# A change to a kernel

A Trainium2 kernel in raw Bass. Each change is traced through the code before it is run; then its result is given, and at the end why.

## The inputs

The reference program's inputs, by name, type and shape:

~~~text
x: float32 [12500, 128]
src: int32 [412500]
dst: int32 [412500]
edge_attr_64: float32 [412500, 64]
L0_gnn_W_in: float32 [128, 128]
L0_gnn_b_in: float32 [128]
L0_gnn_W_out: float32 [128, 128]
L0_gnn_b_out: float32 [128]
L0_gnn_w_ih: float32 [384, 256]
L0_gnn_w_hh: float32 [384, 128]
L0_gnn_b_ih: float32 [384]
L0_gnn_b_hh: float32 [384]
L1_gnn_W1: float32 [320, 128]
L1_gnn_b1: float32 [128]
L1_gnn_W2: float32 [128, 128]
L1_gnn_b2: float32 [128]
L1_gnn_Wa: float32 [64, 1]
L1_gnn_ba: float32 [1]
~~~

## The kernel

This version passes the check below. Parts that the changes do not touch are left out, as marked.

~~~python
import concourse.bass as bass
from concourse import mybir
import numpy as np
F32 = mybir.dt.float32
I32 = mybir.dt.int32
BF16 = mybir.dt.bfloat16
ALU = mybir.AluOpType
ACT = mybir.ActivationFunctionType
AXX = mybir.AxisListType.X
P = 128
N, D, E, BOND = 12500, 128, 412500, 64
NB = -(-N // P)
# ... lines 13 to 16 left out
TP = 125
# ... lines 18 to 20 left out
HALF = RING // 2
# ... lines 22 to 52 left out
PT = 10
# ... lines 54 to 80 left out
        self.engine, self.sem, self.base, self.turn, self.per, self.n = engine, sem, 0, 0, 0, 0
# ... lines 82 to 95 left out
    def wait(self, mark=None):
# ... lines 97 to 104 left out
class Core:
    def __init__(self, nc, ins, out):
# ... lines 107 to 110 left out
        self.iota = self.consts[:, 0:P]
# ... lines 112 to 116 left out
        self.before = sb("before", [P, P], BF16)
        self.after = sb("after", [P, P], BF16)
# ... lines 119 to 138 left out
        self.ba = sb("ba", [P, 1])
        self.sum_out = self.p3_flat[:, 0:(NB + 1) * (D + 1)].rearrange("p (b d) -> p b d", d=D + 1)
        self.spare = self.p3_flat[:, (NB + 1) * (D + 1):(NB + 1) * XW]
        self.bank = [nc.alloc_psum_tensor(f"bank{n}", [P, 512], F32) for n in range(8)]
        self.iota_p = self.bank[7][:, 0:P]
# ... lines 144 to 162 left out
        self.s_w = nc.alloc_semaphore("weights_in")
# ... lines 164 to 166 left out
    def sem(self, name):
        self.stage_sems.append(self.nc.alloc_semaphore(name))
        return self.stage_sems[-1]
# ... lines 170 to 177 left out
def load_constants_and_count(c):
# ... lines 179 to 188 left out
    after = scratch[:, 7000:7000 + TT // 2].bitcast(BF16)
# ... lines 190 to 197 left out
    cross, counts = c.bank[0][0:CG * HU, 0:CG * HV], c.bank[1][0:HU, 0:HV]
# ... lines 199 to 203 left out
    with nc.Block() as block:
# ... lines 205 to 223 left out
        def _(act):
            act.dma_start(c.consts[:, :], ins["consts"]).then_inc(s_const, 16)
            for n, name, width, part in ((W_IN, "W_in", D, P), (W_OUT, "W_out", D, P), (W_IH1, "w_ih1", 3 * D, P),
                                         (W_IH2, "w_ih2", 3 * D, P), (W_HH, "w_hh", 3 * D, P), (W_1A, "W1a", D, P),
                                         (W_1B, "W1b", D, P), (W_2, "W2", D, P), (W_1C, "W1c", D, BOND)):
                act.dma_start(c.weight(n, width, part), ins[name]).then_inc(c.s_w, 16)
            act.dma_start(c.w[0:BOND, W_A * D:W_A * D + 1], ins["Wa"]).then_inc(c.s_w, 16)
            for n, name, width in ((B_IH, "b_ih", 3 * D), (B_HH, "b_hh", 3 * D), (B_1, "b1", D)):
                act.dma_start(c.rows[0:1, n * D:n * D + width], ins[name]).then_inc(c.s_w, 16)
            act.dma_start(c.b2[:, :], ins["b2"].to_broadcast([P, D])).then_inc(c.s_w, 16)
            act.dma_start(c.ba[:, :], ins["ba"].to_broadcast([P, 1])).then_inc(c.s_w, 16)
            act.wait_ge(s_pads, 1)
            for edges in c.edges:
                act.dma_start(edges[SIDE:SIDE + QUADROWS, :].rearrange("(p k) r -> p k r", k=QW),
                             blank.unsqueeze(1).to_broadcast([P, QW, REC])).then_inc(s_out, 16)
# ... lines 239 to 254 left out
        def _(dve):
# ... lines 256 to 265 left out
            nc.vector.tensor_copy(c.iota_b[:, :], c.iota).then_inc(s_z, 1)
            dve.wait_ge(s_ids[1], 32)
            with dve.Fori(0, HSTEPS // 2) as i:
                step.loop(i, 4)
                for n in range(2):
# ... lines 271 to 274 left out
                    for dig, hot, width in ((digits[0], us[n], HU), (digits[1], vs[n], HV)):
                        nc.vector.tensor_tensor(
                            hot, dig.unsqueeze(2).to_broadcast([TP, HC, width]),
                            c.iota[0:TP, 0:width].unsqueeze(1).to_broadcast([TP, HC, width]),
                            ALU.is_equal).then_inc(s_dig, 1)
# ... lines 280 to 289 left out
            nc.vector.tensor_copy(c.flag[:, 0:1], c.bank[2][0:1, 0:1]).then_inc(s_cs, 1)
            nc.vector.tensor_scalar(c.flag[:, 1:2], c.bank[2][0:1, 0:1], 1.0, float(E + P), ALU.min, ALU.mult).then_inc(s_cs, 1)
            dve.wait_ge(s_cs, 3)
        @block.tensor
        def _(pe):
            pe.sem_inc(s_cnt, 1)
            pe.wait_ge(s_z, 8)
            nc.tensor.matmul(cross, zero16[:, 0:1].to_broadcast([TP, CG * HU]),
                             zero16[:, 0:1].to_broadcast([TP, CG * HV]), start=True, stop=False)
# ... lines 299 to 306 left out
            nc.tensor.matmul(cross, zero16[:, 0:1].to_broadcast([TP, CG * HU]),
                             zero16[:, 0:1].to_broadcast([TP, CG * HV]), start=False, stop=True).then_inc(s_cntd, 1)
# ... lines 309 to 314 left out
            nc.tensor.matmul(c.bank[2][0:1, 0:1], viol, c.ones_f[0:TP, 0:1], start=True, stop=True).then_inc(s_flag, 1)
def make_slot_tables(c, jobs, label, scratch):
# ... lines 317 to 325 left out
    with nc.Block() as block:
        @block.sync
        def _(sp):
            for k, (row, slotno, tables, col, limit, shift_by) in enumerate(jobs):
# ... lines 330 to 332 left out
                sp.dma_start(cnt, c.cnt_dram[row:row + 1, :].to_broadcast([P, BK])).then_inc(s_in, 16)
# ... lines 334 to 341 left out
        def _(dve):
            step = Chain(dve, s_step)
            step.link(nc.vector.memset(zero, 0.0))
            for k, (row, slotno, tables, col, limit, shift_by) in enumerate(jobs):
# ... lines 346 to 358 left out
                step.link(nc.vector.tensor_tensor(grid, upto.unsqueeze(1).to_broadcast([P, sg, BK]),
                                                  slotno.unsqueeze(2).to_broadcast([P, sg, BK]), ALU.is_le))
                step.link(nc.vector.reduce_sum(past, grid, AXX))
                step.link(nc.vector.tensor_tensor(grid, grid, tmp.unsqueeze(1).to_broadcast([P, sg, BK]), ALU.mult))
# ... lines 363 to 377 left out
def sort_by_dst(c):
    nc = c.nc
    s_step, s_h, s_rank, s_pos = c.sem("sort_steps"), c.sem("sort_hot"), c.sem("sort_ranks"), c.sem("sort_positions")
    s_run, s_go, s_bond = c.sem("sort_run_in"), c.sem("sort_go"), c.sem("sort_bonds_in")
    s_sc, s_bsc = c.sems("sort_scattered", PT), c.sems("sort_bonds_scattered", PT)
    pairs = c.pairs()
    pair = c.small[0:TP, 0:2 * PT].bitcast(I32).rearrange("p (k b) -> p k b", k=PT)
# ... lines 385 to 389 left out
    ranks, totals = c.bank[0][0:TP, 0:NB], c.bank[1][0:TP, 0:NB]
# ... lines 391 to 395 left out
    with nc.Block() as block:
        @block.sync
        def _(sp):
            sp.dma_start(run, c.run_dram[0:1, 0:NB].to_broadcast([TP, NB])).then_inc(s_run, 16)
            sp.wait_ge(s_run, 16)
        @block.vector
        def _(dve):
            unsorted = nc.vector.value_load(c.flag[0:1, 0:1], min_val=0, max_val=E)
            with dve.If(unsorted > 0):
                step = Chain(dve, s_step)
                dve.wait_ge(s_run, 16)
                with dve.Fori(0, TU) as i:
# ... lines 408 to 411 left out
                    step.link(nc.vector.tensor_copy(pair, pairs[:, bass.ds(i * PT, PT), :]))
                    for k in range(PT):
                        step.link(nc.vector.tensor_scalar(hi_i, pair[:, k, 1:2], 7, None, ALU.logical_shift_right))
                        step.link(nc.vector.tensor_copy(hi, hi_i))
                        nc.vector.tensor_scalar(hot, c.iota_b[0:TP, 0:NB], hi, None, ALU.is_equal).then_inc(s_h, 1)
# ... lines 417 to 434 left out
        def _(pool):
            unsorted = nc.gpsimd.value_load(c.flag[0:1, 0:1], min_val=0, max_val=E)
            with pool.If(unsorted > 0):
                with pool.Fori(0, TU) as i:
                    for k in range(PT):
                        pool.wait_ge(s_bsc[k], 16 * i)
                    pool.sem_inc(s_go, 1)
                    pool.dma_start(bond, bonds[:, bass.ds(i * (PT * BOND), PT * BOND)]).then_inc(s_bond, 16)
                    pool.wait_ge(s_bond, 16 * i + 16)
                    for k in range(PT):
                        pool.wait_ge(s_pos, i * PT + k + 1)
                        pool.sem_inc(s_go, 1)
                        pool.indirect_dma_start(
                            out=c.ids_d, out_offset=bass.IndirectOffsetOnAxis(ap=pos[:, k:k + 1], axis=0),
                            in_=pair[:, k, :], in_offset=None).then_inc(s_sc[k], 16)
# ... lines 450 to 460 left out
def list_ids_by_slot(c):
# ... lines 462 to 472 left out
    turned = [[c.bank[2 * k + n][:, 0:W] for n in range(2)] for k in range(2)]
    runs = c.ids_d
    grouped = lambda ap: ap.rearrange("p (g k) -> p g k", k=HALF)
    with nc.Block() as block:
        @block.sync
        def _(sp):
            with nc.allow_non_contiguous_dma(reason="one start per partition"):
                sp.dma_start(starts, c.d_tables[0].rearrange("o (s p) -> p (o s)", p=P)).then_inc(s_tab, 16)
            sp.dma_start(blocks, c.d_tables[2].to_broadcast([P, SCOLS])).then_inc(s_tab, 16)
# ... lines 482 to 544 left out
def sum_in_first(c):
    nc = c.nc
    s_tab, s_ready, s_zero, s_go = c.sem("p_tables"), c.sem("p_iota"), c.sem("p_zeroed"), c.sem("p_go")
    s_ids, s_g = c.sems("p_ids_in", LOOK), c.sems("p_gathered", DEEP)
    s_hot, s_digits, s_agg, s_acc = c.sem("p_hot"), c.sem("p_digit_hot"), c.sem("p_summed"), c.sem("p_added")
    s_digits_read, s_counted, s_cross = c.sem("p_digits_read"), c.sem("p_counted"), c.sem("p_cross_copied")
    s_cnt, s_out = c.sem("p_counts"), c.sem("p_counts_out")
    s_x = c.sem("p_x_in")
# ... lines 553 to 568 left out
    cross = [c.bank[4 + s][0:HALF * HU, 0:HALF * HV] for s in range(2)]
    counts = c.bank[6][0:HU, 0:2 * HV]
    with nc.Block() as block:
# ... lines 572 to 595 left out
        def _(dve):
            nc.vector.tensor_copy(c.iota_p, c.iota).then_inc(s_ready, 1)
            nc.vector.memset(gath[:, :, D:W], 1.0).then_inc(s_zero, 1)
            nc.vector.memset(c.p3_x[:, NB - 1:NB + 1, :], 0.0).then_inc(s_zero, 1)
            dve.wait_ge(s_zero, 2)
            dve.wait_ge(s_ready, 1)
            def mark(i, g, ahead=0):
# ... lines 603 to 605 left out
                nc.vector.tensor_tensor(hot[g % 2], local.unsqueeze(2).to_broadcast([P, HALF, P]),
                                        c.iota_p.unsqueeze(1).to_broadcast([P, HALF, P]), ALU.is_equal).then_inc(s_hot, 1)
                dve.wait_ge(s_digits_read, u + 1)
                for hot_d, plane, width in ((his[g % 2], SRC_HI, HU), (los[g % 2], SRC_LO, HV)):
                    for s in range(2):
                        digit = ids[g][:, plane + 4 * s, :].bitcast(I32)
                        nc.vector.tensor_tensor(hot_d[:, s, :, :], digit.unsqueeze(2).to_broadcast([P, HALF, width]),
                                                c.iota_p[:, 0:width].unsqueeze(1).to_broadcast([P, HALF, width]),
                                                ALU.is_equal).then_inc(s_digits, 1)
            def turn(i):
                for g in range(LOOK):
# ... lines 617 to 619 left out
                    for k in range(HALF):
                        r, cols = k // 2, slice(k % 2 * W, (k % 2 + 1) * W)
                        if k % 2 == 0:
                            dve.wait_ge(s_agg, u * PAIRS + (GRPS * PAIRS + r + 1))
                        to = c.acc[:, bass.ds(blocks[k], 1), :].rearrange("p o d -> p (o d)")
                        dve.wait_ge(s_acc, u * HALF + (k + 2 * BANKS))
                        nc.vector.tensor_tensor(to, c.bank[r % BANKS][:, cols], to, ALU.add).then_inc(s_acc, 1)
# ... lines 627 to 638 left out
        def _(act):
            act.wait_ge(s_zero, 2)
            act.dma_start(c.p3_x[:, 0:NB - 1, :], c.ins["x"][0:(NB - 1) * P, :].rearrange("(b p) d -> p b d", p=P)).then_inc(s_x, 16)
            act.dma_start(c.p3_x[0:LAST, NB - 1, :], c.ins["x"][(NB - 1) * P:N, :]).then_inc(s_x, 16)
# ... lines 643 to 650 left out
            act.wait_ge(s_x, 32)
            act.wait_ge(c.s_xpad, 16)
        @block.gpsimd
        def _(pool):
            pool.wait_ge(s_zero, 2)
            with pool.Fori(0, TURNS_P) as i:
                for g in range(LOOK):
                    u = i * LOOK + g
                    pool.wait_ge(s_ids[g], 32 * i + 32)
                    pool.wait_ge(s_agg, u * PAIRS + PAIRS)
                    pool.sem_inc(s_go, 1)
# ... lines 662 to 668 left out
        def _(pe):
            pe.sem_inc(s_digits_read, 2)
            pe.sem_inc(s_agg, GRPS * PAIRS)
            pe.sem_inc(s_acc, 2 * BANKS)
            pe.wait_ge(s_zero, 2)
            def count(u, g):
                pe.wait_ge(s_digits, u * 4 + 4)
                for s in range(2):
                    last = nc.tensor.matmul(cross[s], his[g % 2][:, s, :, :].rearrange("p k d -> p (k d)"),
                                            los[g % 2][:, s, :, :].rearrange("p k d -> p (k d)"),
                                            start=False, stop=False, skip_group_check=True)
                last.then_inc(s_digits_read, 1)
            def blank(start):
                for s in range(2):
                    last = nc.tensor.matmul(cross[s], c.zeros_b[:, 0:1].to_broadcast([P, HALF * HU]),
                                            c.zeros_b[:, 0:1].to_broadcast([P, HALF * HV]),
                                            start=start, stop=not start, skip_group_check=True)
                return last
            blank(True)
            with pe.Fori(0, TURNS_P) as i:
                for g in range(LOOK):
                    u = i * LOOK + g
                    count(u, g)
                    pe.wait_ge(s_hot, u + 1)
                    for r in range(PAIRS):
                        pe.wait_ge(s_acc, u * HALF + (2 * r + 2))
                        for k in range(2 * r, 2 * r + 2):
                            at = g % GRPS * HALF + k
                            pe.wait_ge(s_g[at], 32 * i + 16 * (g // GRPS + 1))
                            last = nc.tensor.matmul(c.bank[r % BANKS][:, k % 2 * W:(k % 2 + 1) * W], hot[g % 2][:, k, :],
                                                    gath[:, at, :], start=True, stop=True)
                        last.then_inc(s_agg, 1)
            blank(False).then_inc(s_counted, 1)
            pe.wait_ge(s_cross, 2)
            for s in range(2):
                for t in range(HALF):
                    last = nc.tensor.matmul(counts[:, s * HV:(s + 1) * HV], c.ident[0:HALF * HU, t * HU:(t + 1) * HU],
                                            cross_s[s][:, t * HV:(t + 1) * HV], start=(t == 0), stop=(t == HALF - 1),
                                            skip_group_check=True)
            last.then_inc(s_counted, 1)
def sort_records(c):
    nc = c.nc
    s_tab, s_run, s_first, s_go = c.sem("r_tables"), c.sem("r_run_in"), c.sem("r_first"), c.sem("r_go")
    s_ids, s_bond, s_sc = c.sems("r_ids_in", GRPS), c.sems("r_bonds_in", DEEP), c.sems("r_scattered", DEEP)
    s_hot, s_t, s_tc = c.sem("r_hot"), c.sem("r_turned"), c.sem("r_turned_copied")
    s_rank, s_read, s_x, s_xv, s_pos = (c.sem("r_ranks"), c.sem("r_ranks_read"), c.sem("r_x_done"),
# ... lines 715 to 733 left out
    ranks = c.bank[0][:, 0:QUAD * BK1].rearrange("p (k b) -> p k b", k=QUAD)
    turned = [c.bank[1 + n][:, 0:QUAD * P // 2].bitcast(BF16).rearrange("p (k b) -> p k b", k=QUAD) for n in range(2)]
    found = [c.bank[3 + n][:, :].rearrange("p (k d) -> p k d", k=QUAD) for n in range(2)]
    with nc.Block() as block:
        @block.sync
        def _(sp):
# ... lines 740 to 748 left out
            sp.dma_start(c.blk_s[:, 0:Q_COLS], c.q_tables[2].to_broadcast([P, Q_COLS])).then_inc(s_tab, 16)
# ... lines 750 to 777 left out
        def _(dve):
            nc.vector.memset(rec[:, :, REC - 1], 1.0).then_inc(s_first, 1)
            dve.wait_ge(s_first, 1)
            def decode(i, g, ahead=0):
# ... lines 782 to 784 left out
                nc.vector.tensor_tensor(hot[g % 2], ids[g][:, 0, :].unsqueeze(2).to_broadcast([P, HALF, P]),
                                        c.iota_p.unsqueeze(1).to_broadcast([P, HALF, P]), ALU.is_equal).then_inc(s_hot, 1)
                nc.vector.tensor_tensor(hist[g % 2], ids[g][:, 1, :].bitcast(I32).unsqueeze(2).to_broadcast([P, HALF, BK1]),
                                        c.iota_p[:, 0:BK1].unsqueeze(1).to_broadcast([P, HALF, BK1]),
                                        ALU.is_equal).then_inc(s_hot, 1)
# ... lines 790 to 807 left out
        def _(pe):
            pe.sem_inc(s_xv, 4)
            pe.wait_ge(s_run, 32)
            def count(weights, j, q):
                hot_src = hist[q // 2 % 2][:, QUAD * q % HALF + j, :]
                return nc.tensor.matmul(ranks[:, j, :], weights[:, :], hot_src, start=False, stop=False,
                                        skip_group_check=True)
            def add_total(first, last, j, q):
                hot_src = hist[q // 2 % 2][:, QUAD * q % HALF + j, :]
                return nc.tensor.matmul(ranks[:, first:last, :], c.ones[:, :],
                                        hot_src.unsqueeze(1).to_broadcast([P, last - first, BK1]),
                                        start=False, stop=False, skip_group_check=True)
            def turn_hot(i, q):
                pe.wait_ge(s_hot, i * QUADS + (2 * (q // 2) + 1))
# ... lines 822 to 825 left out
            def rank(i, q):
                pe.wait_ge(s_hot, i * QUADS + (2 * (q // 2) + 2))
# ... lines 828 to 838 left out
            def find(i, q):
                blocks = slot_values(c, mybir.EngineType.PE, D_BLOCKS, i * DEEP + QUAD * q, QUAD)
                pe.wait_ge(s_tc, i * QUADS + (q + 3))
                pe.wait_ge(s_xv, i * (2 * QUADS) + 2 * (q + 1))
                for j in range(QUAD):
                    x = c.p3_x[:, bass.ds(blocks[j], 1), :].rearrange("p o d -> p (o d)")
                    last = nc.tensor.matmul(found[q % 2][:, j, :], hot_t[q % 2][:, j, :], x, start=True, stop=True,
                                            skip_group_check=True)
                last.then_inc(s_x, 1)
            pe.sem_inc(s_tc, 2)
            turn_hot(0, 0)
            for s in range(2):
                nc.tensor.matmul(ranks, c.ones_f[0:1, :], run[:, s, :].unsqueeze(1).to_broadcast([1, QUAD, BK1]),
                                 start=True, stop=False, skip_group_check=True)
                with pe.Fori(s * (TURNS_R // 2), (s + 1) * (TURNS_R // 2)) as i:
                    for q in range(QUADS):
                        rank(i, q)
                        turn_hot(i + (q + 1) // QUADS, (q + 1) % QUADS)
                        find(i, q)
                        catch_up(i, q)
        @block.scalar
        def _(act):
# ... lines 861 to 864 left out
            with act.Fori(0, TURNS_R) as i:
                for q in range(QUADS):
# ... lines 867 to 870 left out
                    act.wait_ge(s_hot, i * QUADS + (2 * (q // 2) + 2))
                    both = rec[:, ks, 0:2 * IDS].rearrange("p k (h w) -> p k h w", h=2)[:, :, :, 0:2]
                    nc.scalar.copy(both, ids[q // 2][:, 2:4, QUAD * q % HALF:QUAD * q % HALF + QUAD]
                                   .rearrange("p j k -> p k j").unsqueeze(2).to_broadcast([P, QUAD, 2, 2])).then_inc(s_xv, 1)
                    act.wait_ge(s_x, i * QUADS + (q + 1))
                    nc.scalar.copy(rec[:, ks, XS:XS + D], found[q % 2]).then_inc(s_xv, 1)
        @block.gpsimd
        def _(pool):
            pool.wait_ge(s_first, 1)
            for s in range(2):
                with pool.Fori(s * (TURNS_R // 2), (s + 1) * (TURNS_R // 2)) as i:
                    for q in range(QUADS):
                        pool.wait_ge(s_pos, i * QUADS + (q + 1))
                        pool.wait_ge(s_xv, i * (2 * QUADS) + (2 * q + 6))
                        pool.sem_inc(s_go, 1)
# ... lines 886 to 891 left out
def sum_rest(c):
    nc = c.nc
    s_zero, s_step, s_go = c.sem("s_zeroed"), c.sem("s_steps"), c.sem("s_go")
# ... lines 895 to 910 left out
    in_bank = [c.bank[n] for n in range(IN_BANKS)]
    out_bank = [c.bank[IN_BANKS + n][:, 0:W] for n in range(QPS)]
    with nc.Block() as block:
# ... lines 914 to 940 left out
        def _(dve):
            step = Chain(dve, s_step)
            nc.vector.memset(gath[:, :, D:W], 1.0).then_inc(s_zero, 1)
            nc.vector.memset(c.sum_out, 0.0).then_inc(s_zero, 1)
            dve.wait_ge(s_zero, 2)
            def prepare_in(i, g, ahead=0):
                a, b = g % 2 * HALF, (g % 2 + 1) * HALF
                dve.wait_ge(s_ids[g], 16 * i + (16 * ahead + 16))
                nc.vector.tensor_tensor(hot_in[:, a:b, :], ids[g][:, 1, :].unsqueeze(2).to_broadcast([P, HALF, P]),
                                        c.iota_p.unsqueeze(1).to_broadcast([P, HALF, P]), ALU.is_equal).then_inc(s_hot_in, 1)
            def prepare_out(i, g, h, ahead=0):
# ... lines 952 to 954 left out
                step.link(nc.vector.tensor_tensor(
                    lo.rearrange("p (j k) -> p j k", k=QW), win[:, g % 2 * QPS + a:g % 2 * QPS + b, :, 0],
                    c.blk_s[:, bass.ds(i * (LOOK * QPS) + ((g + LOOK * ahead) * QPS + a), b - a)]
                    .unsqueeze(2).to_broadcast([P, b - a, QW]), ALU.subtract))
                nc.vector.tensor_tensor(hot_out[:, a * QW:b * QW, :], lo.unsqueeze(2).to_broadcast([P, (b - a) * QW, P]),
                                        c.iota_p.unsqueeze(1).to_broadcast([P, (b - a) * QW, P]),
                                        ALU.is_equal).then_inc(s_hot_out, 1)
# ... lines 962 to 997 left out
        def _(pool):
            pool.wait_ge(s_zero, 2)
            with pool.Fori(0, QSTEPS // LOOK) as i:
                for g in range(LOOK):
                    pool.wait_ge(s_ids[g], 16 * i + 16)
                    pool.wait_ge(s_agg_in, i * (LOOK * PAIRS) + PAIRS * (g + 1))
                    pool.sem_inc(s_go, 1)
# ... lines 1005 to 1011 left out
        def _(pe):
# ... lines 1013 to 1016 left out
            pe.wait_ge(s_zero, 2)
# ... lines 1018 to 1048 left out
def node_update(c):
    nc, ins = c.nc, c.ins
    s_go, s_tab = c.sem("go3"), c.sem("n_tables")
    s_in, s_step, s_t, s_tc = c.sems("n_in", XSLOTS), c.sem("n_steps"), c.sem("n_transposed"), c.sem("n_copied")
    s_zero, s_col, s_fold, s_folded = c.sem("n_zeroed"), c.sem("n_bias_in"), c.sem("n_folds"), c.sem("n_folds_copied")
# ... lines 1054 to 1072 left out
    bias, rest = place(4 * D, 3), place(4 * D, 3)
# ... lines 1074 to 1093 left out
    turned, gates, cand = c.bank[0:2], c.bank[2:4], c.bank[4:6]
# ... lines 1095 to 1097 left out
    with nc.Block() as block:
        @block.sync
        def _(sp):
            sp.wait_ge(s_zero, 4)
# ... lines 1102 to 1108 left out
            sp.dma_start(c.blk_s[:, :], c.s_tables[2].to_broadcast([P, S_COLS])).then_inc(s_tab, 16)
# ... lines 1110 to 1140 left out
        def _(dve):
            step = Chain(dve, s_step)
            nc.vector.memset(col_in, 0.0).then_inc(s_zero, 1)
            nc.vector.memset(col_out, 0.0).then_inc(s_zero, 1)
            nc.vector.memset(third, 0.0).then_inc(s_zero, 1)
            dve.wait_ge(s_zero, 3)
            nc.vector.memset(third[:, 2:3], 1.0).then_inc(s_zero, 1)
            nc.vector.memset(has, 1.0).then_inc(s_zero, 1)
            step.mark(nc.vector.tensor_scalar(rc_in, c.acc[:, :, D], 1.0, None, ALU.max))
            step.mark(nc.vector.tensor_scalar(rc_out, c.sum_out[:, :, D], 1.0, None, ALU.max))
            dve.wait_ge(s_zero, 5)
            for k, sums in enumerate((c.acc, c.sum_out)):
                nc.vector.tensor_scalar(has[:, :, :, k], sums[:, :, D:W].to_broadcast([P, NB + 1, 3]), 1.0, None,
# ... lines 1154 to 1158 left out
            nc.vector.tensor_copy(c.weight(W_IH1, 3 * D), c.bank[0][:, 0:3 * D]).then_inc(s_folded, 1)
            nc.vector.tensor_copy(c.weight(W_IH2, 3 * D), c.bank[1][:, 0:3 * D]).then_inc(s_folded, 1)
            step.mark(nc.vector.tensor_copy(bias[:, 0:3 * D], c.bank[2][0:3, 0:3 * D]))
            step.link(nc.vector.tensor_copy(bias[:, 3 * D:4 * D], c.bank[3][0:3, 0:D]))
            nc.vector.tensor_copy(piece[0], bias).then_inc(s_bias, 1)
            nc.vector.tensor_copy(b1_piece[0], row(B_1)).then_inc(s_bias, 1)
            dve.wait_ge(s_bias, 2)
            step.mark(nc.vector.tensor_tensor(rest, bias, piece[0], ALU.subtract))
# ... lines 1167 to 1173 left out
            def gru(i, j):
# ... lines 1175 to 1184 left out
                dve.sem_inc(s_go, 1)
                step.link(nc.vector.bn_stats(st, y))
                dve.sem_inc(s_go, 1)
# ... lines 1188 to 1213 left out
        def _(pe):
            pe.wait_ge(c.s_w, 15 * 16)
            pe.wait_ge(s_zero, 4)
            pe.wait_ge(s_col, 32)
            nc.tensor.matmul(c.bank[0][:, 0:3 * D], c.weight(W_IN), c.weight(W_IH1, 3 * D), start=True, stop=True)
            nc.tensor.matmul(c.bank[1][:, 0:3 * D], c.weight(W_OUT), c.weight(W_IH2, 3 * D), start=True, stop=True)
            nc.tensor.matmul(c.bank[2][:, 0:3 * D], col_in, c.weight(W_IH1, 3 * D), start=True, stop=False,
                             skip_group_check=True)
            nc.tensor.matmul(c.bank[2][:, 0:3 * D], col_out, c.weight(W_IH2, 3 * D), start=False, stop=False,
                             skip_group_check=True)
            nc.tensor.matmul(c.bank[2][:, 0:2 * D], third, row(B_HH, 2 * D), start=False, stop=False,
                             skip_group_check=True)
            nc.tensor.matmul(c.bank[2][:, 0:3 * D], third, row(B_IH, 3 * D), start=False, stop=True,
                             skip_group_check=True)
            nc.tensor.matmul(c.bank[3][:, 0:D], third, row(B_HH + 2), start=True, stop=True).then_inc(s_fold, 1)
# ... lines 1229 to 1246 left out
            def gate(i, j):
# ... lines 1248 to 1251 left out
                nc.tensor.matmul(gates[n][:, 0:3 * D], in_t, c.weight(W_IH1, 3 * D), start=True, stop=False,
                                 skip_group_check=True)
                nc.tensor.matmul(gates[n][:, 0:3 * D], out_t, c.weight(W_IH2, 3 * D), start=False, stop=False,
                                 skip_group_check=True)
                nc.tensor.matmul(gates[n][:, 0:2 * D], x_t, c.weight(W_HH, 2 * D), start=False, stop=False,
                                 skip_group_check=True)
                nc.tensor.matmul(gates[n][:, 0:3 * D], has_t[n], rows9[:, 0:3 * D], start=False, stop=True,
                                 skip_group_check=True)
# ... lines 1260 to 1277 left out
            def products(g):
                pe.wait_ge(s_htc, g + 1)
                if g >= 2:
                    pe.wait_ge(s_high, g - 1)
                    pe.wait_ge(s_q, g - 1)
                to_p, to_q = c.bank[2 + g % 2], c.bank[4 + g % 2]
                nc.tensor.matmul(by_block(to_p, g), c.ones[0:3, :], b1_rows.unsqueeze(1).to_broadcast([3, len(blocks(g)), D]),
                                 start=True, stop=False, skip_group_check=True)
                for k in range(len(blocks(g))):
                    cols = slice(k * D, (k + 1) * D)
                    nc.tensor.matmul(to_p[:, cols], hT[g % 2][:, cols], c.weight(W_1A), start=False,
                                     stop=(k == len(blocks(g)) - 1), skip_group_check=True)
                    last = nc.tensor.matmul(to_q[:, cols], hT[g % 2][:, cols], c.weight(W_1B), start=True, stop=True,
                                            skip_group_check=True)
                last.then_inc(s_pq, 1)
            transpose(0)
            for g in range(G):
                if g + 1 < G:
                    transpose(g + 1)
                products(g)
        @block.scalar
        def _(act):
            def scale(b, n):
                act.wait_ge(s_t, b + 1)
                for to, sums, rc in ((m_in[n], c.acc, rc_in), (m_out[n], c.sum_out, rc_out)):
                    nc.scalar.activation(to, flat(sums[:, bass.ds(b, 1), 0:D]), ACT.Copy,
# ... lines 1304 to 1315 left out
            def gate(i, j, ahead):
                n, b = j % 2, i * TURN + j
                if ahead > 0:
                    copy(b + 1, 1 - n)
                if ahead > 1:
                    scale(b + 2, n)
                act.wait_ge(s_gate, b + 3)
                nc.scalar.activation(rz[n], gates[n][:, 0:2 * D], ACT.Sigmoid).then_inc(s_sig, 1)
                act.wait_ge(s_pre, b + 3)
                nc.scalar.activation(t3, t2, ACT.Tanh).then_inc(s_tanh, 1)
            with act.Fori(0, TURNS_N - 1) as i:
                for j in range(TURN):
                    gate(i, j, 2)
            for j in range(TURN):
                gate(TURNS_N - 1, j, TURN - 1 - j)
            act.wait_ge(s_var, NB + 2)
            nc.scalar.activation(rstd, rstd, ACT.Sqrt).then_inc(s_std, 1)
            def copy_h(g):
                act.wait_ge(s_ht, g + 1)
                if g >= 2:
                    act.wait_ge(s_pq, g - 1)
                nc.scalar.copy(hT[g % 2][:, 0:size(g)], turned[g % 2][:, 0:size(g)]).then_inc(s_htc, 1)
            def take_products(g):
                act.wait_ge(s_pq, g + 1)
                nc.scalar.copy(those(c.p3_x, g), by_block(c.bank[2 + g % 2], g)).then_inc(s_high, 1)
                if g >= 2:
                    act.wait_ge(s_qout[g % 2], 16 * (g // 2))
                nc.scalar.copy(q[g % 2][:, 0:size(g)], c.bank[4 + g % 2][:, 0:size(g)]).then_inc(s_q, 1)
            copy_h(0)
            for g in range(G):
                if g + 1 < G:
                    copy_h(g + 1)
                take_products(g)
def messages(c):
    nc, ins = c.nc, c.ins
    OCTS, PAIR, BANKS_M = 4, 2 * BOND, ((0, 3), (3, 6), (6, HALF))
    s_zero, s_wide, s_ld, s_g = c.sem("m_zeroed"), c.sem("m_wide_in"), c.sems("m_loaded", OCTS), c.sems("m_gathered", OCTS)
    s_idx, s_lo, s_hot, s_t, s_tc = (c.sem("m_index"), c.sem("m_local"), c.sem("m_onehot"), c.sem("m_transposed"),
                                     c.sem("m_t_copied"))
    s_x, s_pre, s_w, s_msg, s_agg, s_acc = (c.sem("m_pre_done"), c.sem("m_pre_added"), c.sem("m_weights"), c.sem("m_msg"),
                                            c.sem("m_sum_done"), c.sem("m_added"))
    s_go = c.sem("m_go")
    EW, TURNS_M = HEAD + BOND, S_TURNS * RING // (OCTS * HALF)
    ALL = 16 * HALF
    beyond = c.p3_flat[:, (NB + 1) * D:(NB + 1) * XW]
    gath = [beyond[:, g * HALF * D:(g + 1) * HALF * D].rearrange("p (k d) -> p k d", d=D) for g in range(OCTS)]
    top = OCTS * HALF * D
    msg = [beyond[:, top + n * HALF * (D + 1):top + (n + 1) * HALF * (D + 1)].rearrange("p (k d) -> p k d", d=D + 1)
           for n in range(2)]
    assert top + 2 * HALF * (D + 1) <= (NB + 1) * (XW - D)
    edge = [c.part(g * HALF * EW, HALF * EW).rearrange("p (k r) -> p k r", r=2 * EW) for g in range(OCTS)]
    top = OCTS * HALF * EW
    onehot = [c.part(top + g * HALF * P, HALF * P).rearrange("p (k d) -> p k d", d=P) for g in range(OCTS)]
    top += OCTS * HALF * P
    hot_t = [c.part(top + n * HALF * P, HALF * P).rearrange("p (k d) -> p k d", d=P) for n in range(2)]
    top += 2 * HALF * P
    bond_t = [c.part(top + n * HALF // 2 * P, HALF // 2 * P).rearrange("p (k d) -> p k d", d=P) for n in range(2)]
    top += HALF * P
    wide = c.part(top, 2 * D)
    wide_a = c.part(top + 2 * D, 2)
    assert top + 2 * D + 2 <= RINGW
    lo = [c.small[:, 8 * g:8 * g + 8] for g in range(OCTS)]
# ... lines 1378 to 1384 stand in the diff
        def _(sp):
            sp.wait_ge(s_zero, 4)
            for n in range(2):
                sp.dma_start(wide[n * BOND:(n + 1) * BOND, n * D:(n + 1) * D], ins["W1c"]).then_inc(s_wide, 16)
                with nc.allow_non_contiguous_dma(reason="one value per partition"):
                    sp.dma_start(wide_a[n * BOND:(n + 1) * BOND, n:n + 1], ins["Wa"]).then_inc(s_wide, 16)
            for edges, first, last in ((c.edges[0], 0, A_TURNS // 2), (c.edges[1], A_TURNS // 2, TURNS_M + 1)):
                with sp.Fori(first, last) as i:
                    for g in range(OCTS):
                        m = i * OCTS + g
                        starts = slot_values(c, mybir.EngineType.SP, S_STARTS, m * HALF, HALF)
                        sp.wait_ge(s_t, m + (T_0 - OCTS + 1))
                        for k in range(HALF):
                            first_w = k % 2 * HEAD
                            sp.dma_start(edge[g][:, k // 2, k % 2 * EW:(k % 2 + 1) * EW],
                                         edges[bass.ds(starts[k], P), first_w:first_w + EW]).then_inc(s_ld[g], 16)
            for g in range(OCTS):
                sp.wait_ge(s_ld[g], ALL * (TURNS_M + 1))
        @block.vector
        def _(dve):
            nc.vector.memset(c.acc[:, :, :], 0.0).then_inc(s_zero, 1)
            nc.vector.memset(c.p3_x[:, NB, :], 0.0).then_inc(s_zero, 1)
            nc.vector.memset(wide, 0.0).then_inc(s_zero, 1)
            nc.vector.memset(wide_a, 0.0).then_inc(s_zero, 1)
            dve.wait_ge(s_zero, 4)
            def ids_of(g, n):
                return edge[g][:, :, n:2 * EW:2 * EW - HEAD]
            def find(i, g, ahead=0):
                dve.wait_ge(s_ld[g], ALL * i + ALL * (ahead + 1))
                nc.vector.tensor_scalar(gidx[g].rearrange("p (k h) -> p k h", h=2), ids_of(g, 1), float(N - 1), None,
                                        ALU.min).then_inc(s_idx, 1)
                local = lo[g].rearrange("p (k h) -> p k h", h=2)
                block = c.blk_s[:, bass.ds(i * (OCTS * HALF) + (ahead * OCTS + g) * HALF, HALF)]
                nc.vector.tensor_tensor(local, ids_of(g, 0), block.rearrange("p (k h) -> p k h", h=2),
                                        ALU.subtract).then_inc(s_lo, 1)
# ... lines 1420 to 1426 stand in the diff
                    dve.wait_ge(s_g[g], ALL * i + ALL * (ahead + 1))
                    rows = gath[g][:, QUAD * q:QUAD * (q + 1), :]
                    nc.vector.tensor_tensor(rows, x_bank[q][:, :].rearrange("p (k d) -> p k d", d=D), rows,
                                            ALU.add).then_inc(s_pre, 1)
            def add_sums(i, g):
                blocks = slot_values(c, mybir.EngineType.DVE, S_BLOCKS, i * (OCTS * HALF) + g * HALF, HALF)
                for r, (a, b) in enumerate(BANKS_M):
                    dve.wait_ge(s_agg, i * (3 * OCTS) + (AGG_0 + 3 * g + r + 1))
                    for k in range(a, b):
                        dst = c.acc[:, bass.ds(blocks[k], 1), :].rearrange("p o d -> p (o d)")
# ... lines 1437 to 1452 stand in the diff
        def _(pool):
            def gather(i, g):
                pool.wait_ge(s_idx, i * OCTS + (g + 1))
                pool.wait_ge(s_msg, i * (OCTS * HALF) + (MSG_0 - OCTS * HALF + HALF * (g + 1)))
                pool.wait_ge(s_x, i * (2 * OCTS) + (X_0 - 2 + 2 * g))
                pool.sem_inc(s_go, 1)
                for k in range(HALF):
                    pool.indirect_dma_start(
                        out=gath[g][:, k, :], out_offset=None, in_=c.q_dram,
                        in_offset=bass.IndirectOffsetOnAxis(ap=gidx[g][:, k:k + 1], axis=0),
                    ).then_inc(s_g[g], 16)
            with pool.Fori(0, TURNS_M) as i:
                for g in range(OCTS):
                    gather(i, g)
            gather(TURNS_M, 0)
        @block.tensor
        def _(pe):
            for sem, first in ((s_x, X_0), (s_t, T_0), (s_tc, TC_0), (s_pre, PRE_0), (s_w, W_0), (s_msg, MSG_0),
                               (s_agg, AGG_0), (s_acc, ACC_0)):
                pe.sem_inc(sem, first)
            pe.wait_ge(s_zero, 4)
            pe.wait_ge(s_wide, 64)
            def transposes(i, g, ahead=0):
                m = ahead * OCTS + g
                pe.wait_ge(s_hot, i * OCTS + (m + 1))
                pe.wait_ge(s_tc, i * (2 * OCTS) + (TC_0 + 2 * m))
                pe.wait_ge(s_ld[g], ALL * i + ALL * (ahead + 1))
                for k in range(HALF):
                    hot = onehot[g][:, k, :].bitcast(BF16).rearrange("p (d h) -> p d h", h=2)[:, :, 1]
                    nc.tensor.transpose(t_bank[:, k, :], hot, c.ident_b[:, :])
                for k in range(HALF // 2):
                    last = nc.tensor.transpose(b_bank[:, k, :], edge[g][:, k, HEAD:HEAD + 2 * BOND], c.ident)
                last.then_inc(s_t, 1)
            def products(i, g, ahead=0):
                m, n = ahead * OCTS + g, g % 2
                pe.wait_ge(s_tc, i * (2 * OCTS) + (TC_0 + 2 * m + 2))
                pe.wait_ge(s_w, i * OCTS + (W_0 + m))
                for q in range(2):
                    blocks = slot_values(c, mybir.EngineType.PE, S_BLOCKS, i * (OCTS * HALF) + (m * HALF + QUAD * q), QUAD)
                    pe.wait_ge(s_pre, i * (2 * OCTS) + (PRE_0 + 2 * m - 1 + q))
                    for r in range(2):
                        pair = 2 * q + r
                        nc.tensor.matmul(w_bank[:, 2 * pair:2 * pair + 2], bond_t[n][:, pair, :], wide_a, start=True,
                                         stop=True, skip_group_check=True)
                        nc.tensor.matmul(x_bank[q][:, r * 2 * D:(r + 1) * 2 * D], bond_t[n][:, pair, :], wide,
                                         start=True, stop=False, skip_group_check=True)
                        for j in range(2 * r, 2 * r + 2):
                            p = c.p3_x[:, bass.ds(blocks[j], 1), :].rearrange("p o d -> p (o d)")
                            last = nc.tensor.matmul(x_bank[q][:, j * D:(j + 1) * D], hot_t[n][:, QUAD * q + j, :], p,
                                                    start=False, stop=True, skip_group_check=True)
                    last.then_inc(s_x, 1)
            def sum_up(i, g):
                for r, (a, b) in enumerate(BANKS_M):
                    pe.wait_ge(s_acc, i * (OCTS * HALF) + (ACC_0 - HALF + g * HALF + b))
                    pe.wait_ge(s_msg, i * (OCTS * HALF) + (MSG_0 + g * HALF + b))
                    for k in range(a, b):
                        last = nc.tensor.matmul(sums[r][:, (k - a) * (D + 1):(k - a + 1) * (D + 1)], onehot[g][:, k, :],
                                                msg[g % 2][:, k, :], start=True, stop=True, skip_group_check=True)
                    last.then_inc(s_agg, 1)
            transposes(0, 0)
            transposes(0, 1)
# ... lines 1514 to 1521 stand in the diff
            def copies(i, g, ahead=0):
                m, n = ahead * OCTS + g, g % 2
                act.wait_ge(s_t, i * OCTS + (T_0 + m + 1))
                act.wait_ge(s_x, i * (2 * OCTS) + (X_0 - 2 + 2 * m))
                nc.scalar.copy(hot_t[n], t_bank).then_inc(s_tc, 1)
                nc.scalar.copy(bond_t[n], b_bank).then_inc(s_tc, 1)
            def message(i, g):
                n = g % 2
                act.wait_ge(s_agg, i * (3 * OCTS) + (AGG_0 - 3 + 3 * g))
                act.wait_ge(s_x, i * (2 * OCTS) + (X_0 + 2 * g + 2))
                nc.scalar.activation(msg[n][:, :, D], w_bank, ACT.Sigmoid, bias=c.ba[:, :]).then_inc(s_w, 1)
                act.wait_ge(s_w, i * OCTS + (W_0 + g + 1))
                for q in range(2):
                    act.wait_ge(s_pre, i * (2 * OCTS) + (PRE_0 + 2 * g + q + 1))
                    for k in range(QUAD * q, QUAD * (q + 1)):
                        nc.scalar.activation(msg[n][:, k, 0:D], gath[g][:, k, :], ACT.Relu,
                                             scale=msg[n][:, k, D:D + 1]).then_inc(s_msg, 1)
            copies(0, 0)
            copies(0, 1)
            with act.Fori(0, TURNS_M) as i:
                for g in range(OCTS):
                    message(i, g)
                    copies(i, (g + 2) % OCTS, (g + 2) // OCTS)
def finish(c):
    nc = c.nc
    FOUR, CHUNK = 4, 5
    GROUPS_F = -(-NB // FOUR)
    CHUNKS = GROUPS_F // CHUNK
    assert CHUNKS * CHUNK == GROUPS_F
    HB = 14
    s_h, s_t, s_tc, s_m = c.sems("f_h_in", NB // HB), c.sem("f_turned"), c.sem("f_turned_copied"), c.sem("f_products")
    s_a, s_y, s_st, s_ag = c.sem("f_added"), c.sem("f_y"), c.sem("f_stats"), c.sem("f_moments")
    s_var, s_std, s_rec, s_nm = c.sem("f_var"), c.sem("f_std"), c.sem("f_rstd"), c.sem("f_shift")
    s_o, s_out = c.sem("f_norm"), c.sem("f_out")
    y = c.p3_flat[:, 0:NB * D].rearrange("p (b d) -> p b d", d=D)
    sums_t = [c.part(n * FOUR * P, FOUR * P) for n in range(2)]
    top = 2 * FOUR * P
    stats = [c.part(top + n * 32, 6 * FOUR).rearrange("p (j k) -> p j k", k=6) for n in range(2)]
    top += 64
    mv = c.part(top, 2 * NB).rearrange("p (b k) -> p b k", k=2)
    rstd, shift = c.part(top + 2 * NB, NB), c.part(top + 3 * NB, NB)
    turned, product = c.bank[0:2], c.bank[2:6]
    blocks = lambda g: range(FOUR * g, min(FOUR * (g + 1), NB))
    upto = lambda g: min(FOUR * (g + 1), NB)
    chunk = lambda k: slice(FOUR * CHUNK * k, min(FOUR * CHUNK * (k + 1), NB))
    with nc.Block() as block:
        @block.sync
        def _(sp):
            for k in range(NB // HB):
                sp.dma_start(y[:, k * HB:(k + 1) * HB, :],
                             c.h_dram[k * HB * P:(k + 1) * HB * P, :].rearrange("(b p) d -> p b d", p=P)).then_inc(s_h[k], 16)
            for k in range(CHUNKS):
                b = chunk(k)
                sp.wait_ge(s_o, b.stop)
                whole = min(b.stop, NB - 1)
                sp.dma_start(c.out[b.start * P:whole * P, :].rearrange("(b p) d -> p b d", p=P),
                             y[:, b.start:whole, :]).then_inc(s_out, 16)
            sp.dma_start(c.out[(NB - 1) * P:N, :], y[0:LAST, NB - 1, :]).then_inc(s_out, 16)
            sp.wait_ge(s_out, 16 * (CHUNKS + 1))
        @block.tensor
        def _(pe):
            def transposes(g):
# ... lines 1584 to 1590 left out
            for g in range(GROUPS_F):
# ... lines 1592 to 1594 left out
                for j, b in enumerate(blocks(g)):
                    last = nc.tensor.matmul(product[g % 4][:, j * D:(j + 1) * D], sums_t[g % 2][:, j * P:(j + 1) * P],
                                            c.weight(W_2), start=True, stop=True, skip_group_check=True)
# ... lines 1598 to 1601 left out
        def _(act):
            def normalise(g):
                k = g // CHUNK
                act.wait_ge(s_nm, k + 1)
                for b in blocks(g):
                    nc.scalar.activation(y[:, b, :], y[:, b, :], ACT.Identity, scale=rstd[:, b:b + 1],
                                         bias=shift[:, b:b + 1]).then_inc(s_o, 1)
# ... lines 1609 to 1688 left out
def kernel(x, src, dst, edge_attr_64, L0_gnn_W_in, L0_gnn_b_in, L0_gnn_W_out, L0_gnn_b_out, L0_gnn_w_ih,
# ... lines 1690 to 1699 left out
    arrays = {
# ... lines 1701 to 1705 left out
        "b2": a(L1_gnn_b2)[None], "ba": a(L1_gnn_ba)[None],
# ... lines 1707 to 1715 left out
~~~

## The check

Each version is built for the chip and then run in the instruction-level simulator with its race detector on. The run must end, and the outputs must be finite and agree with the reference within bounds. A version can fail by a data race, a semaphore race, a deadlock, NaN or inf, wrong values, a read of memory that it has not written, or a refusal by the build. The simulator fills memory that was never written with NaN and refuses most reads of bytes that still belong to an earlier tile. The race detector takes semaphore waits and drains, with what follows from them, as order. Queue order serves between TensorE's matmuls and transposes, except in the row-tile case below; on another engine it does not order a compute instruction's write after an earlier compute instruction's read, whatever the distance. It also counts as data races, when nothing orders them, two engines on one PSUM bank and 32-partition quadrant, reads included; two matmuls from different row tiles of one tiling mode into one bank and quadrant; and two Pool instructions in which different Q7 cores both read or both write the same 16 partitions, the cores being counted from each operand's start partition. A wait on an engine's compute instruction covers its earlier compute instructions. Most reads of SBUF or PSUM bytes last written under another tensor's name are refused, padding included.

## Change 1, to the kernel above

~~~diff
--- before.py
+++ after.py
@@ -1378,7 +1378,8 @@
     gidx = [c.small[:, 64 + 8 * g:72 + 8 * g].bitcast(I32) for g in range(OCTS)]
     t_bank = c.bank[0][:, :].bitcast(BF16).rearrange("p (k d) -> p k d", d=P)
     b_bank = c.bank[1][:, :].rearrange("p (k d) -> p k d", d=P)
-    x_bank, w_bank, sums = c.bank[2:4], c.bank[4][:, 0:HALF], c.bank[5:8]
+    x_bank, w_bank = c.bank[2:4], c.bank[4][:, 0:HALF]
+    sums = [c.bank[5][:, :], c.bank[6][:, :], c.bank[7][:, P:4 * P]]
     X_0, T_0, TC_0, PRE_0, W_0, MSG_0, AGG_0, ACC_0 = 4, OCTS, 2, 2, 1, OCTS * HALF, 6, HALF
     with nc.Block() as block:
         @block.sync
@@ -1420,7 +1421,7 @@
             def mark_src(i, g, ahead=0):
                 dve.wait_ge(s_lo, i * OCTS + (ahead * OCTS + g + 1))
                 nc.vector.tensor_tensor(onehot[g], lo[g].unsqueeze(2).to_broadcast([P, HALF, P]),
-                                        c.iota.unsqueeze(1).to_broadcast([P, HALF, P]), ALU.is_equal).then_inc(s_hot, 1)
+                                        c.iota_p.unsqueeze(1).to_broadcast([P, HALF, P]), ALU.is_equal).then_inc(s_hot, 1)
             def add_gathered(i, g, ahead=0):
                 for q in range(2):
                     dve.wait_ge(s_x, i * (2 * OCTS) + (X_0 + 2 * (ahead * OCTS + g) + q + 1))
@@ -1437,16 +1438,16 @@
                         dve.wait_ge(s_acc, i * (OCTS * HALF) + (ACC_0 + g * HALF + k))
                         nc.vector.tensor_tensor(dst, sums[r][:, (k - a) * (D + 1):(k - a + 1) * (D + 1)], dst,
                                                 ALU.add).then_inc(s_acc, 1)
+            for g in range(4):
+                find(0, g)
             for g in range(3):
-                find(0, g)
-            for g in range(2):
                 mark_src(0, g)
             add_gathered(0, 0)
             with dve.Fori(0, TURNS_M) as i:
                 for g in range(OCTS):
-                    mark_src(i, (g + 2) % OCTS, (g + 2) // OCTS)
-                    find(i, (g + 3) % OCTS, (g + 3) // OCTS)
                     add_gathered(i, (g + 1) % OCTS, (g + 1) // OCTS)
+                    mark_src(i, (g + 3) % OCTS, (g + 3) // OCTS)
+                    find(i, g, 1)
                     add_sums(i, g)
             dve.wait_ge(s_acc, ACC_0 + S_TURNS * RING)
         @block.gpsimd
@@ -1514,8 +1515,8 @@
             products(0, 0)
             with pe.Fori(0, TURNS_M) as i:
                 for g in range(OCTS):
+                    products(i, (g + 1) % OCTS, (g + 1) // OCTS)
                     transposes(i, (g + 2) % OCTS, (g + 2) // OCTS)
-                    products(i, (g + 1) % OCTS, (g + 1) // OCTS)
                     sum_up(i, g)
         @block.scalar
         def _(act):
~~~

### Trace

1. The diff, hunk by hunk.
 - `sums`: r = 0 and 1 keep banks 5 and 6; r = 2 becomes columns 128 to 511 of bank 7.
 - `mark_src`: the compared row moves from SBUF `c.iota` to `c.iota_p`, bank 7 columns 0 to 127.
 - DVE prologue: finds 0..3 instead of 0..2, marks 0..2 instead of 0..1.
 - DVE loop: add_gathered(g+1), mark_src(g+3), find(g+4), add_sums(g).
 - PE loop: products(g+1) now precedes transposes(g+2); sum_up(g) stays last.

2. Widths. `BANKS_M` gives r = 2 slots 6 and 7, so 2 * 129 = 258 columns, within 384. They occupy 128..385 of bank 7 and do not touch columns 0..127. `start=True` there clears bits and not data, by the Trainium skill's PSUM page, so the iota bytes survive these matmuls.

3. Operand legality. `mark_src` has `lo[g]` in SBUF and `c.iota_p` in PSUM: one PSUM tensor input, which VectorE may take. The output is in SBUF. `add_sums` also has one PSUM input. Legal.

4. Who writes `c.iota_p`? `nc.vector.tensor_copy(c.iota_p, c.iota)` in `sum_in_first`, under the same bank 7 tensor. Printed node_update lines name banks 0 to 5; many of its lines are left out, so later use of bank 7 there cannot be excluded. Nothing printed overwrites it.

5. Are the reordered finds safe? mark_src at m = g+3 waits `s_lo` for m+1 finds. At g=0 that is 4, met by the prologue; at g=1, 5, met by find(0, 0, 1) in trip 0. find(m=g+4) waits for `ALL` * (i+2) on `s_ld[g]`. SP loads edge m only after `s_t` reaches m+1 = T_0+g+1, meaning transposes(g), which waited for mark g. So the `lo[g]` overwrite follows mark g's read. `gidx[g]` was read by gather g, and add_gathered(g) waited on `s_g`. The last find is m = 4*TURNS_M+3, and SP loads that far. Its `blk_s` slice ends at 32*TURNS_M+32; S_COLS is not printed, though SP and `S_STARTS` reach the same m.

6. Is `onehot` reuse safe? mark g+3 writes the slot of g-1. add_sums(g-1) waited for all three `s_agg` increments of g-1, so sum_up(g-1) has finished, with the transposes before it on PE. Safe.

7. Can it deadlock? PE at g=0: products(1) needs `s_tc` 6 (copies 0 and 1), `s_w` 2 (message 0's sigmoid, needing `s_x` 6 from products(0)) and `s_pre` up to 4 from prologue add_gathered(0). All can come. DVE add_gathered(1) needs products(1) and gather(1), which needs `s_x` 4. transposes(2) needs `s_hot` 3, from the prologue. sum_up(0) needs `s_msg` 40 and `s_acc` up to 16, reachable. A middle trip repeats with offsets. At the last trip sum_up and add_sums still pair. No cycle.

8. Bank 7 is now read by DVE in two places and written by PE. For add_sums, the `s_agg` and `s_acc` waits order r = 2. Does anything order `mark_src` against sum_up's r = 2? At i=0, g=0 DVE runs add_gathered(1), then mark_src(3), reading bank 7. PE runs products(1), then transposes(2) with `pe.wait_ge(s_hot, i * OCTS + (m + 1))` = 3, while mark 3 raises `s_hot` to 4. Then sum_up(0), r = 2, waits `s_acc` 8 - 8 + 0 + 8 = 8 (the preset) and `s_msg` 32 + 8 = 40.

9. Could `s_msg` carry the order? message(0) waits `s_agg` 3, `s_x` 6, `s_w` and `s_pre` 3 and 4. Those `s_pre` counts come from add_gathered(0), before the loop. Nothing there follows mark 3. In reverse, mark 3 follows only `s_lo` 4, `s_x` 7 and 8 (products(1)) and `s_g`, all possible before sum_up(0). Neither direction has a wait.

10. Later in the first trip, i=0, g=2: mark 5 raises `s_hot` to 6; transposes(4) waits for 5; sum_up(2) waits for `s_acc` 24, add_sums(1), before mark 5 on DVE. The gap repeats every trip. The previous look-ahead of two would have been covered by the transposes wait; three is not.

11. Do disjoint columns help? No: the PSUM page states that two engines on one bank and quadrant collide even at disjoint columns, and guarding must be by bank. Both accesses span 128 partitions, hence all four quadrants.

12. Weighing: the missing order in steps 8 to 10 exists from the first trip and on every schedule. The unseen bank 7 use in node_update and S_COLS are only possibilities. The forecast is a PSUM bank conflict between `mark_src` reading `c.iota_p` and `sum_up` writing `sums[2]`, reported as a data race.

Verdict before the run: it fails with a data race (chance of passing: 4 in 100).

### Result

The version failed with a data race.

~~~text
PsumBankConflict: PSUM bank conflict (core 0): PE WRITE(bank7) and the earlier DVE READ(bank7) both use PSUM bank 7, partitions 0-31, and nothing orders them: the earlier instruction is DVE instruction #16010 and engine PE is only synchronized with DVE instructions through #16007.
Prior Instruction I-15204 : DVE TensorTensor wait:S[m_local]>=R[DVE_tmp_15201] out=[dt.float32@ring_set+5184:[[10528, 128], [1, 1024]]] in=[dt.float32@small_set+24:[[512, 128], [1, 8], [0, 128]], dt.float32@bank7_set:[[512, 128], [0, 8], [1, 128]]] op=AluOpType.is_equal  update:S[m_onehot]++1
Current Instruction I-16207 :  PE Matmult wait:S[m_msg]>=R[PE_tmp_16204] out=[dt.float32@bank7_set+128:[[512, 128], [1, 129]]] in=[dt.float32@p3_set+17542:[[19008, 128], [1, 129]], dt.float32@ring_set+2880:[[10528, 128], [1, 128]]] start_tensor_calc=True stop_tensor_calc=True tile_size=(128, 128) tile_position=(0, 0) 
~~~

## Trying a fix

Steps 8 to 10 found this fault. The DVE read, #16010, is `mark_src` reading `c.iota_p`; the PE write at bank 7 column 128 is `sum_up`, r = 2, slot 6. PE is synchronized only through #16007, so `sum_up` must wait for mark g+3.

~~~diff
--- before.py
+++ after.py
@@ -1504,4 +1504,5 @@
                     last.then_inc(s_x, 1)
             def sum_up(i, g):
+                pe.wait_ge(s_hot, i * OCTS + (g + 4))
                 for r, (a, b) in enumerate(BANKS_M):
                     pe.wait_ge(s_acc, i * (OCTS * HALF) + (ACC_0 - HALF + g * HALF + b))
~~~

The wait makes `sum_up(g)` follow mark g+3; mark g+4 already follows `add_sums(g)`, which waits for `s_agg`. That closes both directions. Mark g+3 needs products(g+1), earlier on PE, so no cycle arises. The last wait asks for 4 * TURNS_M + 3, exactly the marks made. The remaining risks are left-out `node_update` lines that may overwrite bank 7, and the unprinted S_COLS bounding the last find. Chance of passing: 83 in 100.

The patched version passed the check.

The run confirms that no order but the one from mark g+3 to `sum_up(g)` was missing for this check; the patched version was not run on a chip. The patch cures the fault and keeps the bank 7 row and the marks three ahead. It gives up the overlap of `sum_up(g)` with mark g+3, for r = 0 and 1 too, though these use banks 5 and 6; a wait before r = 2 alone would do.

## Why change 1 failed

The deciding rule, from the Trainium skill's PSUM page and the check, is one engine at a time per bank and quadrant, disjoint columns included. Before the change `mark_src` read `c.iota` in SBUF, so in this phase DVE touched bank 7 in `add_sums` alone, and the `s_agg` and `s_acc` waits ordered that against `sum_up`.

A chip would be harmed when the accesses overlap in time: the page gives `PSUM_COLLISION` and mostly wrong data for the colliding reader.

The trace in hindsight. The forecast was right. Steps 8 and 9 decided it, with step 11 supplying the bank rule.

Step 7 is false at "`s_acc` up to 16": for g = 0 the waits are ACC_0 - HALF + b, so 3, 6 and 8, as step 8 itself has for r = 2. Its conclusion does not depend on that.

The patched version keeps `find(i, g, 1)` over the same range and still reads `c.iota_p`, so its pass settles two doubts: the `S_COLS` bound of step 5 and, in step 4, whether left-out `node_update` lines spoil the iota row in bank 7. It also bears out step 7's freedom from deadlock, since the patched version ends with one wait more than the failing one.

To carry over. When an operand moves into a PSUM bank that another engine accesses, or a look-ahead over such a bank grows, check that every pair of accesses by the two engines to one bank and quadrant is ordered one way or the other, the furthest-ahead one included. Disjoint columns do not count as apart.
